# A change to a kernel

A Trainium2 kernel in raw Bass. Each change is traced through the code before it is run; then its result is given, and at the end why.

## The inputs

From the reference program:

~~~python
kernel_name = 'mk_seq_postln_d2_jaxref_r8_4cc7a8'
~~~

The reference program's inputs, by name, type and shape:

~~~text
L0_attn_hidden_states: float32 [1, 2048, 128]
L0_attn_qkv_w: float32 [384, 128]
L0_attn_q_norm_w: float32 [128]
L0_attn_k_norm_w: float32 [128]
L0_attn_lr_proj_w: float32 [12, 128]
L0_attn_lr_proj_b: float32 [12]
L0_attn_w0: float32 [4, 64, 32]
L0_attn_w1: float32 [4, 32, 64]
L0_attn_w2: float32 [4, 64, 32]
L0_ffn_router_w: float32 [8, 128]
L0_ffn_W1: float32 [8, 128, 512]
L0_ffn_b1: float32 [8, 512]
L0_ffn_W2: float32 [8, 512, 128]
L0_ffn_b2: float32 [8, 128]
L1_attn_Wq: float32 [128, 1024]
L1_attn_Wk: float32 [128, 1024]
L1_attn_Wv: float32 [128, 1024]
L1_attn_Wo: float32 [1024, 128]
L1_attn_bo: float32 [128]
L1_ffn_router_DE: float32 [128, 8]
L1_ffn_w1_eDF: float32 [8, 128, 352]
L1_ffn_w3_eDF: float32 [8, 128, 352]
L1_ffn_w2_eFD: float32 [8, 352, 128]
L1_ffn_ws1_DF: float32 [128, 352]
L1_ffn_ws3_DF: float32 [128, 352]
L1_ffn_ws2_FD: float32 [352, 128]
~~~

## The kernel

This version passes the check below. Parts that the changes do not touch are left out, as marked.

~~~python
from contextlib import ExitStack
import numpy as np
import concourse.bass as bass
import concourse.mybir as mybir
F32 = mybir.dt.float32
F32R = mybir.dt.float32r
BF16 = mybir.dt.bfloat16
I32 = mybir.dt.int32
U32 = mybir.dt.uint32
ALU = mybir.AluOpType
ACT = mybir.ActivationFunctionType
AX = mybir.AxisListType
P = 128
LN_EPS = 1e-5
TILE = 256
TP = TILE // P
CREDIT = 1000
# ... lines 18 to 26 left out
        self.book, self.name, self.n = book, name, n
# ... lines 28 to 38 left out
class Counter:
    def __init__(self, book, name, step, credit=CREDIT):
        self.book, self.name, self.step = book, name, step
# ... lines 42 to 46 left out
    def mark(self, instruction):
        instruction.then_inc(self.sem, self.step)
        self.count += self.step
        return Tick(self, self.count, self.book.loop)
class Queue:
    def __init__(self, book, name, engine):
        self.book, self.name, self.engine = book, name, engine
        self.counter = Counter(book, f"done_{name}", 1)
        self.seen = {}
    def wait(self, *ticks):
        for t in ticks:
            if t is None:
                continue
            loop, value = t.loop, t.value
            if loop is not None and not loop.open:
                value += (loop.n - 1) * loop.per(t.counter)
                loop = None
            key = (t.counter, loop)
            if self.seen.get(key, -1) >= value:
                continue
            self.seen[key] = value
            if loop is None:
                self.engine.wait_ge(t.counter.sem, value)
            else:
                self.engine.wait_ge(t.counter.sem, loop.index * loop.per(t.counter) + value)
    def done(self, instruction):
        return self.counter.mark(instruction)
class Book:
# ... lines 75 to 77 left out
        self.queues = [Queue(self, n, e) for n, e in (
            ("pe", nc.tensor), ("act", nc.scalar), ("dve", nc.vector), ("pool", nc.gpsimd), ("sp", nc.sync))]
        self.names = 0
    def dma(self, name, credit=CREDIT):
        return Counter(self, name, 16, credit)
# ... lines 83 to 94 left out
def bcast(ap, shape):
    return ap.to_broadcast(list(shape))
class Net:
    def __init__(self, nc, ctx, known, io):
        self.nc, self.ctx, self.io = nc, ctx, io
        self.book = Book(nc, ctx, known)
        self.PE, self.A, self.V, self.G, self.S = self.book.queues
        self.psum = ctx.enter_context(nc.psum_tensor("psum", [P, 8, 512], F32))
        self.scratch = None
    def note(self, key, tick):
        book = self.book
        book.events[book.loop.name][key] = tick
        book.found[("event", book.loop.name, key)] = (tick.counter.name, tick.value - tick.loop.start[tick.counter])
    def prev(self, key):
        book, loop = self.book, self.book.loop
        if ("event", loop.name, key) not in book.known:
            return None
# ... lines 112 to 121 stand in the diff
    def __init__(self, n, name):
        self.n, self.name, self.now = n, name, {}
    def get(self, key):
        if key in self.now:
            return self.now[key]
        if self.n.book.loop is not None:
            return self.n.prev(key)
        return self.n.book.events.get(self.name, {}).get(key)
    def put(self, key, tick):
        self.now[key] = tick
        if self.n.book.loop is not None:
            self.n.note(key, tick)
        return tick
# ... lines 135 to 143 left out
    nc, G = n.nc, n.G
    n.ident = n.sb("ident", [P, P])
# ... lines 146 to 148 left out
    n.before = n.sb("before", [P, P])
    n.eps = n.sb("eps", [P, 4])
# ... lines 151 to 155 left out
    def keep(t, pattern, base, mult, op=ALU.is_ge, fill=0.0):
# ... lines 157 to 170 left out
    for t, step, base in ((n.e_less, 1, -8), (n.steps, TILE, 0), (n.count, 1, 0)):
# ... lines 172 to 175 left out
HEADS, DH, HID, CHUNK = 4, 32, 64, 256
TPC = CHUNK // P
# ... lines 178 to 180 left out
def ttt_attention(n, x_all, y_all, stats, t_x):
    nc, io, PE, A, V, G, S, ps = n.nc, n.io, n.PE, n.A, n.V, n.G, n.S, n.psum
    NT = x_all.shape[1]
    NC = NT // TPC
    with ExitStack() as mem:
        sb = lambda name, shape, dt=F32: n.sb("t_" + name, shape, dt, mem)
        xT = sb("xT", [P, NT * P])
# ... lines 188 to 199 left out
        d_w = n.book.dma("ttt_weights")
        for dst, src in (
            (wraw[:, :, :], io["L0_attn_qkv_w"].rearrange("(a p) d -> p a d", p=P)),
            (lraw[:, :], io["L0_attn_lr_proj_w"]),
            (w02[:, 0], io["L0_attn_w0"].rearrange("h i d -> i h d")),
            (w02[:, 1], io["L0_attn_w2"].rearrange("h i d -> i h d")),
            (Wc[:, 2, :], io["L0_attn_w1"].rearrange("h o i -> (h o) i")),
            (nw[:, 0, :], io["L0_attn_q_norm_w"].rearrange("(a d) -> a d", a=1).to_broadcast([P, P])),
            (nw[:, 1, :], io["L0_attn_k_norm_w"].rearrange("(a d) -> a d", a=1).to_broadcast([P, P])),
# ... lines 209 to 214 stand in the diff
        nc.tensor.transpose(ps[:, 0, 384:396], lraw[:, :], n.ident[0:12, 0:12])
        for a in range(2):
            t = PE.done(nc.tensor.transpose(ps[:, 1, a * HID:(a + 1) * HID],
                                            w02[:, a].rearrange("i h d -> i (h d)"), n.ident[0:HID, 0:HID]))
        A.wait(t)
        A.done(nc.scalar.activation(wT[:, :], ps[:, 0, 0:384], ACT.Copy))
        t_wT = A.done(nc.scalar.activation(lwT[:, :], ps[:, 0, 384:396], ACT.Copy))
        V.wait(t, n.t_const)
        t_Wc = V.done(nc.vector.tensor_copy(Wc[:, 0:2, :], ps[:, 1, 0:2 * HID].rearrange("p (a i) -> p a i", a=2)))
        for k, (a, b, _) in enumerate(NS):
            n.t_aI = V.done(nc.vector.tensor_scalar(aI[:, k, :], n.ident[:, :], a / b, None, ALU.mult))
        V.wait(t_w)
# ... lines 227 to 229 left out
        NR = sb("NR", [P, 129])
        Wn = sb("Wn", [P, 3, HID])
        def row_norms(w, t_in, out, t_free):
            A.wait(t_in, t_free)
            t_sq = A.done(nc.scalar.activation(sqw[:, :, :], w[:, :, :], ACT.Square))
            PE.wait(t_sq, n.t_b3)
            t_s = PE.done(nc.tensor.matmul(ps[:, 3, 0:2 * HID], n.blocks[:, :], sqw[:, 0:2, :], start=True, stop=True))
            V.wait(t_sq)
            t_r = V.done(nc.vector.tensor_reduce(rs[:, 0:1], sqw[:, 2, :], AX.X, ALU.add))
            A.wait(t_s, t_r)
            t1 = A.done(nc.scalar.activation(out[:, 0:2 * HID], ps[:, 3, 0:2 * HID], ACT.Sqrt))
            return A.done(nc.scalar.activation(out[:, 128:129], rs[:, 0:1], ACT.Sqrt)), t1
        def blocks_of(m, t_w, *t_free):
            V.wait(t_w, *t_free)
            return V.done(nc.vector.tensor_tensor(WB[:, m, :, :], bcast(Wc[:, m, :].unsqueeze(1), [P, HEADS, HID]), n.mask4[:, :, :], ALU.mult))
        n.t_b3 = None
        V.wait(t_Wc)
        A.wait(t_w)
        t_N0, _ = row_norms(Wc, t_Wc, N0, None)
# ... lines 249 to 255 stand in the diff
        V.wait(k, t_lb)
        t_z = V.done(nc.vector.tensor_tensor(z[:, :].rearrange("p (a b) -> p a b", a=NT),
                                             ps[:, 2, 0:NT * 12].rearrange("p (a b) -> p a b", a=NT),
                                             bcast(lb[:, :].unsqueeze(1), [P, NT, 12]), ALU.add))
# ... lines 260 to 287 left out
        s2 = sb("s2", [P, 16])
        qTs, kTs, vTs = (sb(a, [P, CHUNK]) for a in ("qTs", "kTs", "vTs"))
# ... lines 290 to 296 stand in the diff
                lhs = xTs[:, t * P:(t + 1) * P]
                ev["p_qk"] = PE.done(nc.tensor.matmul(ps[:, 1, t * 256:(t + 1) * 256], lhs, wT[:, 0:256], start=True, stop=True))
                ev["used_xT"] = PE.done(nc.tensor.matmul(ps[:, 2, t * P:(t + 1) * P], lhs, wT[:, 256:384], start=True, stop=True))
            def weigh():
                k1, k2 = ev["p_qk"], ev["used_xT"]
                A.wait(k1, prev("s2"))
                ev["sq"] = A.done(nc.scalar.activation(sq[:, :, :].rearrange("p a b -> p (a b)"), ps[:, 1, :], ACT.Square))
                A.wait(k2, prev("turned"), prev("scaled"))
                ev["vv"] = A.done(nc.scalar.activation(vv[:, :, :].rearrange("p a b -> p (a b)"), ps[:, 2, 0:256], ACT.Copy))
                V.wait(ev["sq"], prev("turned"), prev("scaled"))
# ... lines 307 to 343 left out
            def transposes():
                PE.wait(ev["qk"], ev["vv"], *t_bank())
                for m in range(3):
                    for t in range(TPC):
                        src = vv[:, t, :] if m == 2 else qw[:, t, m * P:(m + 1) * P]
                        bank, at = ((0, 0), (0, 256), (2, 256))[m]
# ... lines 350 to 365 left out
        def prev(key):
            return n.prev(key) if n.book.loop is not None else n.book.events.get("scan", {}).get(key)
        def turn_w1():
            PE.wait(prev("WB2"), prev("y"))
            for g in range(2):
                t = PE.done(nc.tensor.transpose(ps[:, 7, g * P:(g + 1) * P],
                                                WB[:, 2, 2 * g:2 * g + 2, :].rearrange("p a b -> p (a b)"), n.ident[:, :]))
            return t
        def keep_w1(t):
            V.wait(t, prev("o"))
            return V.done(nc.vector.tensor_copy(W1T[:, :, :].rearrange("p a b -> p (a b)"), ps[:, 7, 0:256]))
        def forward_products(t_ready):
            PE.wait(prev("WB1"), t_ready, prev("X5"))
# ... lines 379 to 383 left out
            A.wait(t, prev("hq"))
# ... lines 385 to 388 left out
        def gate_job(t_q):
            G.wait(t_q, prev("o"))
# ... lines 391 to 393 left out
        def forward_output(t_h, t_w1t):
            PE.wait(t_h, t_w1t)
            for t in range(TPC):
                for g in range(2):
                    k = PE.done(nc.tensor.matmul(ps[:, 7, t * P:(t + 1) * P], hq[:, g * 256 + t * P:g * 256 + (t + 1) * P],
                                                 W1T[:, g, :], start=(g == 0), stop=(g == 1)))
            return k
        def residual(c, k):
            V.wait(k)
            yc = y_all[:, bass.ds(c * TPC, TPC), :]
            t_y = V.done(nc.vector.tensor_tensor(yc, ps[:, 7, 0:256].rearrange("p (a b) -> p a b", a=TPC),
                                                 x_all[:, bass.ds(c * TPC, TPC), :], ALU.add))
            V.wait(t_y)
            for t in range(TPC):
                t_st = V.done(nc.vector.bn_stats(stats[:, bass.ds(c * TPC + t, 1), :].rearrange("p a s -> p (a s)"),
                                                 y_all[:, bass.ds(c * TPC + t, 1), :].rearrange("p a d -> p (a d)")))
            return t_y, t_st
        def update(c):
# ... lines 412 to 415 left out
            PE.wait(prev("ready"))
            tk = [None] * 3
            for m, lhs in ((0, kTs), (1, kTs), (2, vTs)):
                PE.wait(prev(f"WB{m}"))
# ... lines 420 to 443 left out
            t_h = gate_job(t_qa)
            t_w1t = keep_w1(turn_w1())
            PE.wait(prev("X5"))
# ... lines 447 to 483 left out
            for it, (_, cb, cc) in enumerate(NS):
# ... lines 485 to 492 left out
                for m in range(3):
                    PE.wait(tAb[m])
                    tAA[m] = PE.done(nc.tensor.matmul(ps[:, 4 + m, P:2 * P], Ab[:, m, :], Ab[:, m, :], start=True, stop=True))
                    G.wait(tAb[m], prev("X5"))
# ... lines 497 to 513 left out
            t_Wn = V.done(nc.vector.scalar_tensor_tensor(Wn[:, :, :], ps[:, 4:7, 256:256 + HID], NS[-1][1], Wc[:, :, :], ALU.mult, ALU.add))
            n.note("X5", t_Wn)
            t_r, _ = row_norms(Wn, t_Wn, NR, None)
# ... lines 517 to 533 left out
            t_y, t_st = residual(c, k_o)
# ... lines 535 to 540 left out
            part()
        n.settle()
# ... lines 543 to 588 stand in the diff
    nc, V, G = n.nc, n.V, n.G
    NT, E = logits.shape[1:]
# ... lines 591 to 606 left out
def capacity(n, sb, logits, mx, hot, t_mx, t_hot, cap):
    nc, V, A, PE = n.nc, n.V, n.A, n.PE
    NT, E = hot.shape[1:]
    ps = n.psum
# ... lines 611 to 638 left out
    free = [None, None]
    for i in range(NT):
        s = i % 2
        V.wait(free[s])
# ... lines 643 to 655 left out
        free[s] = PE.done(k)
    V.wait(free[s], t_hot)
# ... lines 658 to 669 left out
def dispatch(n, sb, hot, t_hot, tiles, bank, slots, experts):
    nc, V, PE = n.nc, n.V, n.PE
    NT, E = hot.shape[1:]
    ps = n.psum
# ... lines 674 to 689 left out
    src, d = 0, 1
    while d < NT:
# ... lines 692 to 695 left out
        src, d = 1 - src, 2 * d
# ... lines 697 to 722 left out
    a = V.done(nc.vector.tensor_reduce(sl[:, :], pos[:, :, :], AX.X, ALU.add))
    V.wait(a)
    return V.done(nc.vector.tensor_copy(slots[:, :], sl[:, :])), t_te
def scatter(n, rows, x_all, slots, t_in, name):
    n.G.wait(*t_in)
    d = n.book.dma(name, 0)
# ... lines 729 to 747 stand in the diff
        self.x_rows, self.y_rows = (r.rearrange("(t p) d -> p t d", p=P) for r in (x_rows, y_rows))
        self.xt, self.xT, self.yT, self.yt = (sb("tile_" + a, [P, 2, TILE]) for a in ("x", "xT", "yT", "y"))
        self.bank_in, self.bank_out = bank_in, bank_out
        self.d_x = [n.book.dma(f"{name}_x{u}") for u in range(2)]
        self.d_y = [n.book.dma(f"{name}_y{u}") for u in range(2)]
    def load(self, t, u):
        n, c = self.n, self.c
        n.S.wait(c.get(f"in{u}"))
# ... lines 756 to 765 left out
    def turn_out(self, t, u):
# ... lines 767 to 775 left out
        n.S.wait(k)
        c.put(f"st{u}", self.d_y[u].mark(n.nc.sync.dma_start(
            self.y_rows[:, bass.ds(t * TP, TP), :], self.yt[:, u, :].rearrange("p (a d) -> p a d", a=TP))))
    def run(self, tiles, experts, prepare_up, prepare_down, up, down):
        def step(t, s, load=True, prep=True, out=True, dn=True):
# ... lines 781 to 802 left out
        step(0, 0, out=False, dn=False)
        step(1, 1, out=False)
        pairs = (tiles - 6) // 2
        self.c.loop(pairs, lambda i: [step(2 * i + 2 + u, u) for u in range(2)])
        for t in range(2 * pairs + 2, tiles + 2):
            if t < tiles:
                step(t, t % 2, t + 3 < tiles, t + 1 < tiles)
            else:
                self.turn_out(t - 2, t % 2)
# ... lines 812 to 818 stand in the diff
    NT = x_all.shape[1]
    cap = -(-NT * P * 5 // (4 * E))
# ... lines 821 to 840 stand in the diff
            nc.tensor.transpose(ps[:, 2, (c + 1) * E:(c + 2) * E], b1raw[:, c * P:(c + 1) * P], n.ident[0:E, 0:E])
        t = PE.done(nc.tensor.transpose(ps[:, 2, (FC + 1) * E:(FC + 2) * E], b2raw[:, :], n.ident[0:E, 0:E]))
        V.wait(t)
        t_rT = V.done(nc.vector.tensor_copy(rT[:, :], ps[:, 2, 0:E]))
# ... lines 845 to 851 stand in the diff
            t_xT = transpose_all(n, x_all, xT, t_x)
            PE.wait(t_b2)
            t_lg, logits = router(n, xT, rT[:, :], t_xT, 2)
            mx, hot, t_mx, t_hot = top_one(n, tb, logits, t_lg)
# ... lines 856 to 862 stand in the diff
        get, put = tl.c.get, tl.c.put
        S.wait(t_sc)
        V.wait(t_w, t_te)
        def prepare_up(e, u):
            V.wait(get(f"up{u}"))
            put(f"W1{u}", V.done(nc.vector.tensor_copy(W1s[:, u, :], W1[:, bass.ds(e * F, F)])))
# ... lines 869 to 874 left out
        def up(u):
            PE.wait(get(f"xT{u}"), get(f"W1{u}"), get(f"h{u}"))
            hp = ps[:, 2 * u:2 * u + 2, :].rearrange("p b t -> p (b t)")
            for c in range(FC):
                k = PE.done(nc.tensor.matmul(hp[:, c * TILE:(c + 1) * TILE], W1s[:, u, c * P:(c + 1) * P], tl.xT[:, u, :], start=True, stop=True))
                if c % 2:
                    A.wait(k, get(f"b1{u}"), get(f"dn{u}"))
                    for b in (c - 1, c):
                        r = A.done(nc.scalar.activation(h[:, u, b * TILE:(b + 1) * TILE], hp[:, b * TILE:(b + 1) * TILE], ACT.Relu,
                                                        bias=bs[:, u, b:b + 1]))
            put(f"up{u}", k)
            put(f"h{u}", r)
        def down(u):
            PE.wait(get(f"h{u}"), get(f"W2{u}"), get(f"yT{1 - u}"))
            for c in range(FC):
                k = nc.tensor.matmul(ps[:, 5, 0:TILE], W2s[:, u, c * P:(c + 1) * P], h[:, u, c * TILE:(c + 1) * TILE],
                                     start=(c == 0), stop=(c == FC - 1))
            put(f"dn{u}", PE.done(k))
# ... lines 893 to 903 stand in the diff
    D = 64
    QT = 512
    NU = T // QT
    pairs = io["L1_attn_Wq"].shape[1] // (2 * D)
    scale = 1.0 / float(np.sqrt(D))
    POOL = 704
    SLOT = ((0, 1), (2, 3))
    B_O, B_P, B_M = 4, 5, 6
# ... lines 912 to 919 stand in the diff
        Pb = sb("Pb", [P, 4, 2 * QT])
        acc = sb("acc", [P, 2, 2 * QT])
        Or = sb("Or", [P, 2, QT])
        On = sb("On", [P, QT])
        mx = sb("mx", [P, 2, 4, NU])
# ... lines 925 to 935 stand in the diff
            if n.book.loop is not None:
                return n.prev(key)
            return n.book.events.get("heads", {}).get(key)
        def put(key, tick):
            state[key] = tick
            if n.book.loop is not None:
# ... lines 942 to 958 stand in the diff
            k = PE.done(nc.tensor.matmul(ps[:, bank, :], Wk[:, par, h].rearrange("p a d -> p (a d)"), xT[:, at], start=True, stop=True))
            put(f"Wk{par}", k)
            A.wait(k, get(f"K{par}"))
            A.done(nc.scalar.activation(K1[:, par, h, at], ps[:, bank, :], ACT.Copy))
# ... lines 963 to 968 stand in the diff
            put(f"Kready{par}{h}", k)
        def values_job(par, qt, bank):
            PE.wait(get(f"dq{par}"), get(f"B{bank}"))
            for i in range(4):
                k = nc.tensor.matmul(ps[:, bank, i * P:(i + 1) * P], xT[:, (4 * qt + i) * P:(4 * qt + i + 1) * P], Wv[:, par, :], start=True, stop=True)
# ... lines 974 to 979 left out
        def queries_job(par, u, qt, h, bank):
            PE.wait(get(f"dq{par}"), get(f"B{bank}"))
# ... lines 982 to 987 left out
            k = A.done(nc.scalar.activation(full[D:P, :], ps[D:P, bank, :], ACT.Copy))
            put(f"B{bank}", k)
            G.wait(k, get("pool_last"))
            k = G.done(nc.gpsimd.tensor_tensor(M1[D:P, u, h, :], full[D:P, :], M1[D:P, u, h, :].bitcast(F32), ALU.subtract))
            put("full_read", put("pool_last", k))
# ... lines 993 to 999 stand in the diff
            put(f"mx{h}", V.done(nc.vector.tensor_reduce(mx[:, h, qc, quarter:quarter + 1], ps[:, bank, :], AX.X, ALU.max)))
            put(f"B{bank}", get(f"mx{h}"))
# ... lines 1002 to 1008 left out
        def row_job(u, h, bank):
            PE.wait(get(f"mx_read{h}"), get(f"B{bank}"))
            for qc in range(4):
                k = nc.tensor.matmul(ps[D:D + 1, bank, qc * P:(qc + 1) * P], nm[:, h, qc:qc + 1], n.ident[:, :], start=True, stop=True)
# ... lines 1013 to 1015 left out
            k = A.done(nc.scalar.activation(M2[D:D + 1, u, h, :], ps[D:D + 1, bank, :], ACT.Copy))
            put(f"B{bank}", k)
# ... lines 1018 to 1024 stand in the diff
                k = nc.tensor.matmul(ps[:, b[h], :], K2[0:D + 1, par, h, at], M2[0:D + 1, u, h, :], start=False, stop=True)
# ... lines 1026 to 1028 left out
            buf = step % 4
# ... lines 1030 to 1063 left out
        def sums_job(u, bank):
            PE.wait(get("addv"), get("addg"), get(f"B{bank}"))
# ... lines 1066 to 1068 left out
        def reciprocal_job(u, part, bank):
            at = slice(part * P, (part + 1) * P)
# ... lines 1071 to 1078 left out
        def output_job(par, qt, bank):
            PE.wait(get("On"), get(f"B{bank}"), get(f"do{par}"))
            k = PE.done(nc.tensor.matmul(ps[:, bank, :], Wo[:, par, :], On[:, :], start=True, stop=True))
            put("On_free", k)
            put(f"Wo{par}", k)
            yq = y_all[:, 4 * qt:4 * qt + 4, :]
            V.wait(k, get(f"y{qt}"))
# ... lines 1086 to 1100 stand in the diff
            for qt in range(NU):
                keys_job(0, qt, h, (6, 7, 0, 1)[qt])
        for k in range(8 * NU):
            max_job(0, 0, k, (2, 3, 6, 7)[k % 4])
            if k % 8 == 7:
                values_job(0, k // 8, 4 + k // 8 % 2)
# ... lines 1107 to 1115 stand in the diff
            units = 2 * NU
            for g in range(units):
                a, qt, u = g // NU, g % NU, g % 2
# ... lines 1119 to 1122 left out
                for kc in range(STEPS):
                    step = g * STEPS + kc
# ... lines 1125 to 1159 left out
                if qt == NU - 1:
                    put(f"K{a}", get(f"Klast{a}"))
                    if not last:
                        load_qkv(2 * i + a + 2, a)
                if qt == 0:
                    if not (last and a == 1):
# ... lines 1166 to 1174 stand in the diff
        state.clear()
        n.book.run("heads", pairs // 2 - 1, lambda i: (state.clear(), body(i, False)))
        state.clear()
        body(pairs // 2 - 1, True)
        sums_job(1, B_M + 1)
        for part in range(4):
# ... lines 1181 to 1199 stand in the diff
    FP, FL = FC * P, F - (FC - 1) * P
    NT = x_all.shape[1]
    tiles = n.tiles
    QT = 512
    with ExitStack() as mem:
        sb = lambda name, shape, dt=F32: n.sb("g_" + name, shape, dt, mem)
# ... lines 1206 to 1216 left out
        d_w = [n.book.dma(f"gated_weights{i}") for i in range(3)]
        S.wait(t_pad)
        full = (FC - 1) * P
        t_w = [None] * 3
        for part, dst, src in (
            (0, rT[:, :], io["L1_ffn_router_DE"]),
            (1, ws13[:, 0, 0:F], io["L1_ffn_ws1_DF"]), (1, ws13[:, 1, 0:F], io["L1_ffn_ws3_DF"]),
            (1, ws2[:, 0:FC - 1, :], io["L1_ffn_ws2_FD"][0:full, :].rearrange("(c p) d -> p c d", p=P)),
            (1, ws2[0:FL, FC - 1, :], io["L1_ffn_ws2_FD"][full:F, :]),
            (2, w13[:, :, 0, :], io["L1_ffn_w1_eDF"].rearrange("e p f -> p e f")),
            (2, w13[:, :, 1, :], io["L1_ffn_w3_eDF"].rearrange("e p f -> p e f")),
            (2, w2v[0:FL, :, FC - 1, :], io["L1_ffn_w2_eFD"][:, full:F, :].rearrange("e p d -> p e d")),
# ... lines 1229 to 1235 stand in the diff
            tb = lambda name, shape, dt=F32: n.sb("gr_" + name, shape, dt, tmp)
            gate = tb("gate", [P, NT])
            t_xT = transpose_all(n, x_all, xT, t_x)
            PE.wait(t_w[0])
            t_lg, logits = router(n, xT, rT[:, :], t_xT, 2)
# ... lines 1241 to 1244 left out
            t_xg = G.done(nc.gpsimd.tensor_tensor(xg[:, :, :], x_all[:, :, :], bcast(gate[:, :].unsqueeze(2), [P, NT, P]), ALU.mult))
            t_slots, t_te = dispatch(n, tb, hot, t_hot, tiles, 3, slots, experts)
            n.settle()
        t_sc = scatter(n, n.x_rows[1], xg, slots, (t_slots, t_xg, n.t_zero), "gated_scatter")
        sg = sb("sg", [P, FC, QT])
        hh = sb("hh", [P, FC, QT])
        def shared(i):
            PE.wait(n.prev("t"), n.prev("h"))
# ... lines 1253 to 1257 left out
            for c in range(FC):
                A.wait(ks[c], n.prev("h"))
# ... lines 1260 to 1263 left out
                V.wait(k, ks[FC + c], n.prev("down"))
                k = V.done(nc.vector.tensor_tensor(hh[:, c, :], ps[:, 3 + c, :], sg[:, c, :], ALU.mult))
            n.note("h", k)
            PE.wait(k, n.prev("y"))
# ... lines 1268 to 1273 left out
            at = bass.ds(i * 4, 4)
            n.note("y", V.done(nc.vector.tensor_tensor(y_all[:, at, :], ps[:, 6, :].rearrange("p (a d) -> p a d", a=4),
                                                       x_all[:, at, :], ALU.add)))
        PE.wait(t_w[1])
# ... lines 1278 to 1282 left out
        get, put = tl.c.get, tl.c.put
        S.wait(t_sc)
        V.wait(t_w[2], t_te)
# ... lines 1286 to 1291 left out
        def up(u):
            PE.wait(get(f"xT{u}"), get(f"w13{u}"), get("gated"))
            hp = ps[:, 0:6, :].rearrange("p b t -> p (b t)")
            at = [3 * u * 512 + b * TILE for b in range(6)]
# ... lines 1296 to 1305 left out
        def down(u):
# ... lines 1307 to 1309 left out
                                     start=(c == 0), stop=(c == FC - 1))
            put(f"dn{u}", PE.done(k))
# ... lines 1312 to 1318 stand in the diff
    with ExitStack() as ctx:
        n = Net(nc, ctx, known, io)
        NT = io["L0_attn_hidden_states"].shape[1] // P
        E = io["L0_ffn_W1"].shape[0]
        n.tiles = NT * P // TILE + E
        n.experts = E
        constants(n)
        x_all = n.sb("x_all", [P, NT, P])
        y_all = n.sb("y_all", [P, NT, P])
        stats = n.sb("stats", [P, NT, 6])
        n.mv = n.sb("mv", [P, NT, 2])
        n.sd = n.sb("sd", [P, NT])
        n.x_rows = [nc.dram_tensor(f"x_rows{i}", (n.tiles * TILE, P), F32, kind="Internal").ap() for i in range(2)]
        n.y_rows = [nc.dram_tensor(f"y_rows{i}", (n.tiles * TILE, P), F32, kind="Internal").ap() for i in range(2)]
# ... lines 1333 to 1341 left out
        src = io["L0_attn_hidden_states"] if not start else debug["x"]
        t_in = d_in.mark(nc.sync.dma_start(x_all[:, :, :], src.rearrange("b (t p) d -> p (b t) d", p=P)))
        n.V.wait(t_in)
        d = n.book.dma("dbg")
        def dump(name, src, t):
# ... lines 1347 to 1370 stand in the diff
        'L0_ffn_W2', 'L0_ffn_b2', 'L1_attn_Wq', 'L1_attn_Wk', 'L1_attn_Wv', 'L1_attn_Wo', 'L1_attn_bo',
        'L1_ffn_router_DE', 'L1_ffn_w1_eDF', 'L1_ffn_w3_eDF', 'L1_ffn_w2_eFD', 'L1_ffn_ws1_DF', 'L1_ffn_ws3_DF',
        'L1_ffn_ws2_FD']
def kernel(**inputs):
# ... lines 1375 to 1378 left out
    for _ in range(2):
        nc = _bacc.Bacc("TRN2", target_bir_lowering=False, num_devices=1)
        io = {name: nc.dram_tensor(f"in_{name}_dram", arrays[f"in_{name}_dram"].shape, F32, kind="ExternalInput").ap()
# ... lines 1382 to 1386 left out
~~~

## The check

Each version is built for the chip and then run in the instruction-level simulator with its race detector on. The run must end, and the outputs must be finite and agree with the reference within bounds. A version can fail by a data race, a semaphore race, a deadlock, NaN or inf, wrong values, a read of memory that it has not written, or a refusal by the build. The simulator fills memory that was never written with NaN and refuses most reads of bytes that still belong to an earlier tile.

## Change 1, to the kernel above

~~~diff
--- before.py
+++ after.py
@@ -112,10 +112,10 @@
         name, offset = book.known[("event", loop.name, key)]
         counter = next(c for c in book.counters if c.name == name)
         return Tick(counter, loop.start[counter] + offset - loop.per(counter), loop)
-    def settle(self, *queues):
+    def settle(self, *dmas):
         ticks = [Tick(q.counter, q.counter.count) for q in self.book.queues]
-        for q in queues or self.book.queues:
-            q.wait(*ticks)
+        for q in self.book.queues:
+            q.wait(*ticks, *dmas)
     def sb(self, name, shape, dt=F32, ctx=None):
         return (ctx or self.ctx).enter_context(self.nc.sbuf_tensor(name, shape, dt))
 class Carry:
@@ -209,6 +209,7 @@
             (lb[:, :], io["L0_attn_lr_proj_b"].rearrange("(a d) -> a d", a=1).to_broadcast([P, 12])),
         ):
             t_w = d_w.mark(nc.sync.dma_start(dst, src))
+        n.prefetch()
         PE.wait(t_w, n.t_const)
         for a in range(3):
             nc.tensor.transpose(ps[:, 0, a * P:(a + 1) * P], wraw[:, a, :], n.ident[:, :])
@@ -249,7 +250,7 @@
         V.wait(t_w)
         WB0 = {f"WB{m}": blocks_of(m, t_Wc) for m in range(3)}
         t_xT = transpose_all(n, x_all, xT, t_x, (4, 5, 6))
-        PE.wait(t_xT, t_wT)
+        PE.wait(*t_xT, t_wT)
         for i in range(NT):
             k = PE.done(nc.tensor.matmul(ps[:, 2, i * 12:(i + 1) * 12], xT[:, i * P:(i + 1) * P], lwT[:, :], start=True, stop=True))
         z, s_, w_, w2_, ac, lr = (sb(a, [P, NT * 12]) for a in ("z", "s_", "w_", "w2_", "ac", "lr"))
@@ -290,7 +291,7 @@
         k0s, k2s, v1s = (sb(f"{a}s", [P, TPC, P]) for a in ("k0", "k2", "v1"))
         def project(c, ev, prev, t_bank, t_used):
             def turn():
-                G.wait(prev("used_xT"), t_xT)
+                G.wait(prev("used_xT"), t_xT[-1])
                 ev["xTs"] = G.done(nc.gpsimd.tensor_copy(xTs[:, :], xT[:, bass.ds(c * CHUNK, CHUNK)]))
             def product(t):
                 PE.wait(ev["xTs"], t_wT, *t_bank())
@@ -543,46 +544,49 @@
         n.book.run("scan", NC - 1, update)
         t_q, t_qa = forward_products(prev("ready"))
         t_h = gate_job(t_qa)
-        return residual(NC - 1, forward_output(t_h, keep_w1(turn_w1())))[1]
-def row_stats(n, y_all, stats, t, eng_wait=True):
-    n.V.wait(t)
-    for i in range(y_all.shape[1]):
-        t = n.V.done(n.nc.vector.bn_stats(stats[:, i, :], y_all[:, i, :]))
-    return t
-def layer_norm(n, y_all, stats, t_stats, out):
+        t = residual(NC - 1, forward_output(t_h, keep_w1(turn_w1())))[1]
+        n.settle()
+        return lambda: [norm_group(n, g, y_all, stats, t, x_all, True) for g in range(NT // GROUP)]
+GROUP = 4
+def norm_group(n, g, y_all, stats, t, out, have_stats=False):
     nc, V, A = n.nc, n.V, n.A
-    NT = y_all.shape[1]
+    tiles = range(g * GROUP, (g + 1) * GROUP)
+    at = slice(g * GROUP, (g + 1) * GROUP)
     mv, sd = n.mv, n.sd
-    V.wait(t_stats)
-    for i in range(NT):
+    V.wait(t)
+    if not have_stats:
+        for i in tiles:
+            t = V.done(nc.vector.bn_stats(stats[:, i, :], y_all[:, i, :]))
+        V.wait(t)
+    for i in tiles:
         t = V.done(nc.vector.bn_aggr(mv[:, i, :], stats[:, i, :]))
     A.wait(t)
-    t = A.done(nc.scalar.activation(sd[:, :], mv[:, :, 1:2].rearrange("p a b -> p (a b)"), ACT.Sqrt, bias=n.eps[:, 1:2]))
+    t = A.done(nc.scalar.activation(sd[:, at], mv[:, at, 1:2].rearrange("p a b -> p (a b)"), ACT.Sqrt, bias=n.eps[:, 1:2]))
     V.wait(t)
-    t = V.done(nc.vector.reciprocal(sd[:, :], sd[:, :]))
+    t = V.done(nc.vector.reciprocal(sd[:, at], sd[:, at]))
     V.wait(t)
-    for i in range(NT):
-        t = V.done(nc.vector.tensor_scalar(out[:, i, :], y_all[:, i, :], mv[:, i, 0:1], sd[:, i:i + 1],
-                                           ALU.subtract, ALU.mult))
+    for i in tiles:
+        t = V.done(nc.vector.tensor_scalar(out[:, i, :], y_all[:, i, :], mv[:, i, 0:1], sd[:, i:i + 1], ALU.subtract, ALU.mult))
     return t
-def transpose_all(n, x_all, xT, t_x, banks=(0, 1)):
+def transpose_all(n, x_all, xT, t_x, banks=(0, 1), after=None):
     nc, PE, A = n.nc, n.PE, n.A
-    PE.wait(t_x)
     free = [None] * len(banks)
-    for g in range(x_all.shape[1] // 4):
+    ticks = []
+    for g in range(x_all.shape[1] // GROUP):
         k = g % len(banks)
-        PE.wait(free[k])
-        for i in range(4):
-            t = PE.done(nc.tensor.transpose(n.psum[:, banks[k], i * P:(i + 1) * P], x_all[:, 4 * g + i, :], n.ident[:, :]))
+        PE.wait(t_x[g], free[k])
+        for i in range(GROUP):
+            t = PE.done(nc.tensor.transpose(n.psum[:, banks[k], i * P:(i + 1) * P], x_all[:, GROUP * g + i, :], n.ident[:, :]))
         A.wait(t)
         free[k] = A.done(nc.scalar.activation(xT[:, g * 512:(g + 1) * 512], n.psum[:, banks[k], :], ACT.Copy))
-    return free[k]
+        ticks.append(free[k])
+    return ticks
 def router(n, xT, rT, t_in, bank):
     nc, PE = n.nc, n.PE
     E = rT.shape[1]
-    PE.wait(t_in)
     NT = xT.shape[1] // P
     for i in range(NT):
+        PE.wait(t_in[i // GROUP])
         t = PE.done(nc.tensor.matmul(n.psum[:, bank, i * E:(i + 1) * E], xT[:, i * P:(i + 1) * P], rT, start=True, stop=True))
     return t, n.psum[:, bank, 0:NT * E].rearrange("p (t e) -> p t e", e=E)
 def top_one(n, sb, logits, t_logits):
@@ -729,19 +733,19 @@
     for i in range(x_all.shape[1]):
         t = d.mark(n.nc.gpsimd.indirect_dma_start(rows, bass.IndirectOffsetOnAxis(slots[:, i:i + 1], 0), x_all[:, i, :], None))
     return t
-def gather_add(n, rows, got, slots, t_in, name, base, y_all, stats):
+def gather_norm(n, rows, got, slots, t_in, name, base, y_all, stats, out):
     n.G.wait(*t_in)
     NT = got.shape[1]
-    d = [n.book.dma(f"{name}{g}", 0) for g in range(NT // 4)]
-    ticks = [d[i // 4].mark(n.nc.gpsimd.indirect_dma_start(got[:, i, :], None, rows, bass.IndirectOffsetOnAxis(slots[:, i:i + 1], 0)))
+    d = [n.book.dma(f"{name}{g}", 0) for g in range(NT // GROUP)]
+    ticks = [d[i // GROUP].mark(n.nc.gpsimd.indirect_dma_start(got[:, i, :], None, rows, bass.IndirectOffsetOnAxis(slots[:, i:i + 1], 0)))
              for i in range(NT)]
-    for i in range(0, NT, 4):
-        n.V.wait(ticks[i + 3])
-        t = n.V.done(n.nc.vector.tensor_tensor(y_all[:, i:i + 4, :], base[:, i:i + 4, :], got[:, i:i + 4, :], ALU.add))
-        n.V.wait(t)
-        for k in range(4):
-            t = n.V.done(n.nc.vector.bn_stats(stats[:, i + k, :], y_all[:, i + k, :]))
-    return t
+    t_out = []
+    for g in range(NT // GROUP):
+        at = slice(g * GROUP, (g + 1) * GROUP)
+        n.V.wait(ticks[g * GROUP + GROUP - 1])
+        t = n.V.done(n.nc.vector.tensor_tensor(y_all[:, at, :], base[:, at, :], got[:, at, :], ALU.add))
+        t_out.append(norm_group(n, g, y_all, stats, t, out))
+    return t_out
 class Tiles:
     def __init__(self, n, sb, name, x_rows, y_rows, bank_in, bank_out):
         self.n, self.c = n, Carry(n, name)
@@ -812,7 +816,23 @@
                 if t == tiles:
                     down(1 - t % 2)
         return [self.c.get(f"st{u}") for u in range(2)]
-def relu_experts(n, x_all, y_all, stats, t_x):
+def relu_weights(n, mem):
+    io = n.io
+    E, _, F = io["L0_ffn_W1"].shape
+    n.relu_w = [n.sb("r_" + a, shape, F32, mem) for a, shape in (
+        ("W1", [P, E * F]), ("W2", [P, E * F]), ("b1raw", [E, F]), ("b2raw", [E, P]), ("rraw", [E, P]))]
+def relu_loads(n):
+    nc, io = n.nc, n.io
+    E = io["L0_ffn_W1"].shape[0]
+    W1, W2, b1raw, b2raw, rraw = n.relu_w
+    d_s, d_w = n.book.dma("relu_small"), n.book.dma("relu_weights")
+    for dst, src in ((rraw[:, :], io["L0_ffn_router_w"]), (b1raw[:, :], io["L0_ffn_b1"]), (b2raw[:, :], io["L0_ffn_b2"])):
+        t_s = d_s.mark(nc.sync.dma_start(dst, src))
+    for dst, src in ((W1[:, :].rearrange("p (e f) -> p e f", e=E), io["L0_ffn_W1"].rearrange("e p f -> p e f")),
+                     (W2[:, :].rearrange("p (g d) -> p g d", d=P), io["L0_ffn_W2"].rearrange("e (c p) d -> p (e c) d", p=P))):
+        t_w = d_w.mark(nc.sync.dma_start(dst, src))
+    n.relu_ready = t_s, t_w
+def relu_experts(n, x_all, y_all, stats, finish):
     nc, io, PE, A, V, G, S, ps = n.nc, n.io, n.PE, n.A, n.V, n.G, n.S, n.psum
     E, _, F = io["L0_ffn_W1"].shape
     FC = F // P
@@ -821,20 +841,12 @@
     tiles = n.tiles
     with ExitStack() as mem:
         sb = lambda name, shape, dt=F32: n.sb("r_" + name, shape, dt, mem)
-        W1 = sb("W1", [P, E * F])
-        W2 = sb("W2", [P, E * FC * P])
+        W1, W2, b1raw, b2raw, rraw = n.relu_w
+        t_s, t_w = n.relu_ready
+        t_x = finish()
         b1 = sb("b1", [P, E * FC])
-        b1raw = sb("b1raw", [E, F])
         b2 = sb("b2", [P, E])
-        b2raw = sb("b2raw", [E, P])
-        rraw = sb("rraw", [E, P])
         rT = sb("rT", [P, E])
-        d_s, d_w = n.book.dma("relu_small"), n.book.dma("relu_weights")
-        for dst, src in ((rraw[:, :], io["L0_ffn_router_w"]), (b1raw[:, :], io["L0_ffn_b1"]), (b2raw[:, :], io["L0_ffn_b2"])):
-            t_s = d_s.mark(nc.sync.dma_start(dst, src))
-        for dst, src in ((W1[:, :].rearrange("p (e f) -> p e f", e=E), io["L0_ffn_W1"].rearrange("e p f -> p e f")),
-                         (W2[:, :].rearrange("p (g d) -> p g d", d=P), io["L0_ffn_W2"].rearrange("e (c p) d -> p (e c) d", p=P))):
-            t_w = d_w.mark(nc.sync.dma_start(dst, src))
         PE.wait(t_s)
         nc.tensor.transpose(ps[:, 2, 0:E], rraw[:, :], n.ident[0:E, 0:E])
         for c in range(FC):
@@ -845,7 +857,7 @@
         t_b1 = V.done(nc.vector.tensor_copy(b1[:, :].rearrange("p (e c) -> p c e", c=FC),
                                             ps[:, 2, E:E + FC * E].rearrange("p (c e) -> p c e", c=FC)))
         t_b2 = V.done(nc.vector.tensor_copy(b2[:, :], ps[:, 2, (FC + 1) * E:(FC + 2) * E]))
-        slots, experts = sb("slots", [P, NT], U32), sb("experts", [1, tiles], I32)
+        slots, experts = n.slots, sb("experts", [1, tiles], I32)
         with ExitStack() as tmp:
             tb = lambda name, shape, dt=F32: n.sb("rr_" + name, shape, dt, tmp)
             xT = tb("xT", [P, NT * P])
@@ -856,7 +868,7 @@
             t_hot = capacity(n, tb, logits, mx, hot, t_mx, t_hot, cap)
             t_slots, t_te = dispatch(n, tb, hot, t_hot, tiles, 4, slots, experts)
             n.settle()
-        t_sc = scatter(n, n.x_rows[0], x_all, slots, (t_slots, t_x, n.t_zero), "relu_scatter")
+        t_sc = scatter(n, n.x_rows[0], x_all, slots, (t_slots, *t_x, n.t_zero), "relu_scatter")
         W1s, W2s, h = (sb(a, [P, 2, w]) for a, w in (("W1s", F), ("W2s", F), ("h", FC * TILE)))
         bs = sb("bs", [P, 2, FC + 1])
         tl = Tiles(n, sb, "relu_tiles", n.x_rows[0], n.y_rows[0], 4, 6)
@@ -893,11 +905,28 @@
             A.wait(get(f"dn{u}"), get(f"b2{u}"), get(f"out{u}"))
             put(f"yT{u}", A.done(nc.scalar.activation(tl.yT[:, u, :], ps[:, 5, 0:TILE], ACT.Identity, bias=bs[:, u, FC:FC + 1])))
         t_st = tl.run(tiles, experts, prepare_up, prepare_down, up, down)
-        got = sb("got", [P, NT, P])
-        t = gather_add(n, n.y_rows[0], got, slots, t_st, "relu_gather", x_all, y_all, stats)
-        n.settle()
-        return t
-def softmax_attention(n, x_all, y_all, stats, t_x):
+        n.settle(*t_st)
+        return lambda: gather_norm(n, n.y_rows[0], y_all, slots, t_st, "relu_gather", x_all, y_all, stats, x_all)
+def att_load_qkv(n, pair, par):
+    Wq, Wk, Wv, _, _ = n.att_w
+    cols = slice(pair * P, (pair + 1) * P) if isinstance(pair, int) else bass.ds(pair * P, P)
+    d = n.att_d[0][par]
+    for dst, name in ((Wq, "L1_attn_Wq"), (Wk, "L1_attn_Wk")):
+        for twice in range(2):
+            d.mark(n.nc.sync.dma_start(dst[:, par, :, twice, :], n.io[name][:, cols].rearrange("p (h d) -> p h d", h=2)))
+    return d.mark(n.nc.sync.dma_start(Wv[:, par, :], n.io["L1_attn_Wv"][:, cols]))
+def att_load_o(n, pair, par):
+    rows = slice(pair * P, (pair + 1) * P) if isinstance(pair, int) else bass.ds(pair * P, P)
+    return n.att_d[1][par].mark(n.nc.sync.dma_start(n.att_w[3][:, par, :], n.io["L1_attn_Wo"][rows, :]))
+def attention_weights(n):
+    D = 64
+    n.att_w = (*(n.sb(f"att_{a}", [P, 2, 2, 2, D]) for a in ("Wq", "Wk")),
+               *(n.sb(f"att_{a}", [P, 2, P]) for a in ("Wv", "Wo")), n.sb("att_b", [P, 1]))
+    n.att_d = [[n.book.dma(f"att_{a}{u}") for u in range(2)] for a in ("w", "wo")]
+def attention_loads(n):
+    n.t_bo = n.book.dma("att_bo").mark(n.nc.sync.dma_start(n.att_w[4][:, :], n.io["L1_attn_bo"].rearrange("(d a) -> d a", a=1)))
+    n.att_ready = {"dq0": att_load_qkv(n, 0, 0), "dq1": att_load_qkv(n, 1, 1), "do0": att_load_o(n, 0, 0), "do1": att_load_o(n, 0, 1)}
+def softmax_attention(n, x_all, y_all, stats, finish):
     nc, io, PE, A, V, G, S, ps = n.nc, n.io, n.PE, n.A, n.V, n.G, n.S, n.psum
     NT = x_all.shape[1]
     T = NT * P
@@ -912,8 +941,7 @@
     with ExitStack() as mem:
         sb = lambda name, shape, dt=F32: n.sb("a_" + name, shape, dt, mem)
         xT = sb("xT", [P, T])
-        Wq, Wk = (sb(a, [P, 2, 2, 2, D]) for a in ("Wq", "Wk"))
-        Wv, Wo = (sb(a, [P, 2, P]) for a in ("Wv", "Wo"))
+        Wq, Wk, Wv, Wo, bo = n.att_w
         K1, K2 = (sb(a, [P, 2, 2, T], F32R) for a in ("K1", "K2"))
         M1, M2 = (sb(a, [P, 2, 2, QT], F32R) for a in ("M1", "M2"))
         Vb = sb("Vb", [P, 2, NT, P])
@@ -925,11 +953,8 @@
         nm = sb("nm", [P, 2, 4])
         rec = sb("rec", [P, QT])
         full = sb("full", [P, QT])
-        bo = sb("bo", [P, 1])
-        d_q = [n.book.dma(f"att_w{u}") for u in range(2)]
-        d_o = [n.book.dma(f"att_wo{u}") for u in range(2)]
-        d_b = n.book.dma("att_bo")
-        state = {}
+        d_q, d_o = n.att_d
+        state = dict(n.att_ready)
         def get(key):
             if key in state:
                 return state[key]
@@ -942,17 +967,11 @@
                 n.note(key, tick)
             return tick
         def load_qkv(pair, par):
-            cols = slice(pair * P, (pair + 1) * P) if isinstance(pair, int) else bass.ds(pair * P, P)
             S.wait(get(f"Wq{par}"), get(f"Wk{par}"), get(f"Wv{par}"))
-            for dst, name in ((Wq, "L1_attn_Wq"), (Wk, "L1_attn_Wk")):
-                for twice in range(2):
-                    d_q[par].mark(nc.sync.dma_start(dst[:, par, :, twice, :],
-                                                    io[name][:, cols].rearrange("p (h d) -> p h d", h=2)))
-            put(f"dq{par}", d_q[par].mark(nc.sync.dma_start(Wv[:, par, :], io["L1_attn_Wv"][:, cols])))
+            put(f"dq{par}", att_load_qkv(n, pair, par))
         def load_o(pair, par):
-            rows = slice(pair * P, (pair + 1) * P) if isinstance(pair, int) else bass.ds(pair * P, P)
             S.wait(get(f"Wo{par}"))
-            put(f"do{par}", d_o[par].mark(nc.sync.dma_start(Wo[:, par, :], io["L1_attn_Wo"][rows, :])))
+            put(f"do{par}", att_load_o(n, pair, par))
         def keys_job(par, qt, h, bank):
             at = slice(qt * QT, (qt + 1) * QT)
             PE.wait(get(f"dq{par}"), get(f"B{bank}"))
@@ -963,6 +982,7 @@
             A.wait(get("full_read"))
             k = A.done(nc.scalar.activation(full[0:D, :], ps[0:D, bank, :], ACT.Copy))
             put(f"B{bank}", k)
+            put(f"Khigh{par}{h}", k)
             G.wait(k, get(f"K{par}"), get("pool_last"))
             k = G.done(nc.gpsimd.tensor_tensor(K2[0:D, par, h, at], full[0:D, :], K1[0:D, par, h, at].bitcast(F32), ALU.subtract))
             put("full_read", put("pool_last", k))
@@ -993,7 +1013,7 @@
             put(f"Q{u}{h}", k)
         def max_job(par, u, k, bank):
             h, qc, quarter = k // 16, (k % 16) // 4, k % 4
-            PE.wait(get(f"Q{u}{h}"), get(f"Kready{par}{h}"), get(f"B{bank}"))
+            PE.wait(get(f"Q{u}{h}"), get(f"Khigh{par}{h}"), get(f"B{bank}"))
             t = PE.done(nc.tensor.matmul(ps[:, bank, :], M1[:, u, h, qc * P:(qc + 1) * P],
                                          K1[:, par, h, quarter * QT:(quarter + 1) * QT], start=True, stop=True))
             V.wait(t, get(f"mx_read{h}"))
@@ -1018,7 +1038,7 @@
             put(f"M2ready{u}{h}", k)
         def scores(step, par, u, kc):
             b = SLOT[step % 2]
-            PE.wait(get(f"slot{step % 2}"), get(f"M2ready{u}0"), get(f"M2ready{u}1"), get(f"Kready{par}1"))
+            PE.wait(get(f"slot{step % 2}"), get(f"M2ready{u}0"), get(f"M2ready{u}1"), get(f"Kready{par}0"), get(f"Kready{par}1"))
             for h in range(2):
                 at = slice(kc * P, (kc + 1) * P)
                 nc.tensor.matmul(ps[:, b[h], :], K1[:, par, h, at], M1[:, u, h, :], start=True, stop=False)
@@ -1086,15 +1106,12 @@
             k = V.done(nc.vector.tensor_tensor(yq, ps[:, bank, :].rearrange("p (a d) -> p a d", a=4), yq, ALU.add))
             put(f"B{bank}", k)
             put(f"y{qt}", k)
-        t_b = d_b.mark(nc.sync.dma_start(bo[:, :], io["L1_attn_bo"].rearrange("(d a) -> d a", a=1)))
-        load_qkv(0, 0)
-        load_qkv(1, 1)
-        load_o(0, 0)
-        t_one = G.done(nc.gpsimd.memset(K2[D:D + 1, :, :, :].bitcast(F32), 1.0))
-        A.wait(t_b, t_x)
-        t_y = A.done(nc.scalar.activation(y_all[:, :, :], bcast(bo[:, :].unsqueeze(2), [P, NT, P]), ACT.Copy))
+        t_one = V.done(nc.vector.memset(K2[D:D + 1, :, :, :].bitcast(F32), 1.0))
+        t_x = finish()
+        V.wait(n.t_bo, *t_x)
+        V.done(nc.vector.tensor_copy(y_all[:, :, :], bcast(bo[:, :].unsqueeze(2), [P, NT, P])))
         t_xT = transpose_all(n, x_all, xT, t_x, (0, 1, 2, 3))
-        PE.wait(t_xT)
+        PE.wait(*t_xT)
         for h in range(2):
             queries_job(0, 0, 0, h, 4 + h)
         for h in range(2):
@@ -1107,9 +1124,6 @@
             if k == 20:
                 max_row_job(0, 0, 0)
         max_row_job(0, 1, 1)
-        n.settle()
-        ready = dict(state)
-        state.clear()
         STEPS = NT
         MAX_AT = [(kc, point) for kc in range(3, 14) for point in range(3)]
         def body(i, last):
@@ -1166,9 +1180,7 @@
                         load_o(2 * i + a + 1, 1 - a)
         V.done(nc.vector.memset(acc[:, 1, :], 1.0))
         V.done(nc.vector.memset(Or[:, 1, :], 0.0))
-        S.wait(ready["dq0"])
-        k = d_o[1].mark(nc.sync.dma_start(Wo[:, 1, :], io["L1_attn_Wo"][0:P, :]))
-        PE.wait(k)
+        PE.wait(get("do1"))
         n.settle()
         scores(0, 0, 0, 0)
         n.settle()
@@ -1181,19 +1193,22 @@
             reciprocal_job(1, part, B_M + 1)
         normalise_job(1)
         output_job(1, NU - 1, B_P)
-        for qt in range(NU):
-            PE.wait(get(f"y{qt}"))
-            for i in range(4):
-                k = PE.done(nc.tensor.transpose(ps[:, qt, i * P:(i + 1) * P], y_all[:, 4 * qt + i, :], n.ident[:, :]))
-            at = slice(4 * qt, 4 * qt + 4)
-            V.wait(k)
-            t = V.done(nc.vector.tensor_tensor(y_all[:, at, :], ps[:, qt, :].rearrange("p (a d) -> p a d", a=4), x_all[:, at, :], ALU.add))
-            V.wait(t)
-            for i in range(4 * qt, 4 * qt + 4):
-                t = V.done(nc.vector.bn_stats(stats[:, i, :], y_all[:, i, :]))
+        ready = [get(f"y{qt}") for qt in range(NU)]
         n.settle()
-        return t
-def gated_experts(n, x_all, y_all, stats, t_x):
+        return lambda: attention_norm(n, x_all, y_all, stats, ready)
+def attention_norm(n, x_all, y_all, stats, ready):
+    nc, PE, V, ps = n.nc, n.PE, n.V, n.psum
+    t_out = []
+    for qt, t_y in enumerate(ready):
+        PE.wait(t_y)
+        for i in range(GROUP):
+            k = PE.done(nc.tensor.transpose(ps[:, qt, i * P:(i + 1) * P], y_all[:, GROUP * qt + i, :], n.ident[:, :]))
+        at = slice(GROUP * qt, GROUP * qt + GROUP)
+        V.wait(k)
+        t = V.done(nc.vector.tensor_tensor(y_all[:, at, :], ps[:, qt, :].rearrange("p (a d) -> p a d", a=GROUP), x_all[:, at, :], ALU.add))
+        t_out.append(norm_group(n, qt, y_all, stats, t, x_all))
+    return t_out
+def gated_experts(n, x_all, y_all, stats, finish):
     nc, io, PE, A, V, G, S, ps = n.nc, n.io, n.PE, n.A, n.V, n.G, n.S, n.psum
     E, _, F = io["L1_ffn_w1_eDF"].shape
     FC = -(-F // P)
@@ -1229,7 +1244,8 @@
             *((2, w2v[:, :, c, :], io["L1_ffn_w2_eFD"][:, c * P:(c + 1) * P, :].rearrange("e p d -> p e d")) for c in range(FC - 1)),
         ):
             t_w[part] = d_w[part].mark(nc.sync.dma_start(dst, src))
-        slots, experts = sb("slots", [P, NT], U32), sb("experts", [1, tiles], I32)
+        t_x = finish()
+        slots, experts = n.slots, sb("experts", [1, tiles], I32)
         xT = sb("xT", [P, NT * P])
         xg = sb("xg", [P, NT, P])
         with ExitStack() as tmp:
@@ -1312,7 +1328,7 @@
             A.wait(get(f"dn{u}"), get(f"out{u}"))
             put(f"yT{u}", A.done(nc.scalar.activation(tl.yT[:, u, :], ps[:, 7, 0:TILE], ACT.Copy)))
         t_st = tl.run(tiles, experts, prepare_up, prepare_down, up, down)
-        t = gather_add(n, n.y_rows[1], xg, slots, (*t_st, t_sc), "gated_gather", y_all, y_all, stats)
+        t = gather_norm(n, n.y_rows[1], xg, slots, (*t_st, t_sc), "gated_gather", y_all, y_all, stats, x_all)
         n.settle()
         return t
 def program(nc, known, io, out, debug=None, start=0):
@@ -1347,24 +1363,28 @@
             if debug and name in debug:
                 n.S.wait(t)
                 n.S.wait(d.mark(nc.sync.dma_start(debug[name].rearrange("(t p) d -> p t d", p=P), src[:, :, :])))
-        if start < 1:
-            t = ttt_attention(n, x_all, y_all, stats, t_in)
-            dump("y1", y_all, t)
-            t_in = layer_norm(n, y_all, stats, t, x_all)
-            dump("x1", x_all, t_in)
-        n.settle()
-        if start < 2:
-            t = relu_experts(n, x_all, y_all, stats, t_in)
-            t_in = layer_norm(n, y_all, stats, t, x_all)
-            dump("x2", x_all, t_in)
+        n.slots = n.sb("slots", [P, NT], U32)
+        attention_weights(n)
+        n.prefetch = lambda: (relu_loads(n), attention_loads(n))
+        groups = range(NT // GROUP)
+        finish = lambda: [t_in for _ in groups]
+        with ExitStack() as relu_mem:
+            relu_weights(n, relu_mem)
+            if start < 1:
+                finish = ttt_attention(n, x_all, y_all, stats, finish())
+            else:
+                n.prefetch()
+            if start < 2:
+                finish = relu_experts(n, x_all, y_all, stats, finish)
         if start < 3:
-            t = softmax_attention(n, x_all, y_all, stats, t_in)
-            t_in = layer_norm(n, y_all, stats, t, x_all)
-            dump("x3", x_all, t_in)
-        t = gated_experts(n, x_all, y_all, stats, t_in)
-        t_in = layer_norm(n, y_all, stats, t, x_all)
-        n.S.wait(t_in, n.t_zero)
-        n.S.wait(d.mark(nc.sync.dma_start(out.rearrange("b (t p) d -> p (b t) d", p=P), x_all[:, :, :])))
+            finish = softmax_attention(n, x_all, y_all, stats, finish)
+        t = gated_experts(n, x_all, y_all, stats, finish)
+        d_out = n.book.dma("out")
+        for g in groups:
+            n.S.wait(t[g], n.t_zero)
+            t_out = d_out.mark(nc.sync.dma_start(out.rearrange("b (g a p) d -> g p (b a) d", p=P, a=GROUP)[g],
+                                                 x_all[:, g * GROUP:(g + 1) * GROUP, :]))
+        n.S.wait(t_out)
         return n.book.found
 _INS = ['L0_attn_hidden_states', 'L0_attn_qkv_w', 'L0_attn_q_norm_w', 'L0_attn_k_norm_w', 'L0_attn_lr_proj_w',
         'L0_attn_lr_proj_b', 'L0_attn_w0', 'L0_attn_w1', 'L0_attn_w2', 'L0_ffn_router_w', 'L0_ffn_W1', 'L0_ffn_b1',
~~~

### Trace

1. Hunks in order.
 - `settle` now takes DMA ticks, and every queue waits for them.
 - ttt calls `n.prefetch()` after its own weight DMAs. `t_xT` becomes a list, unpacked for PE and indexed `[-1]` for G.
 - ttt settles and returns a lambda. `norm_group` works on 4 tiles of `mv`, `sd`, `stats` and `out`. `transpose_all` and `router` take a tick per group.
 - `gather_norm` joins gather, add and norm.
 - relu weights move to `n.relu_w`, and `slots` becomes `n.slots`. The relu `got` buffer becomes `y_all`.
 - Attention weights move to `n.att_w`, their counters to `n.att_d`, and the ready ticks to `n.att_ready`.
 - `max_job` waits for `Khigh` (ACT) instead of `Kready` (Pool). `scores` also waits for `Kready{par}0`.
 - The `K2` row memset and the bias fill of `y_all` move to V. One settle, the `state.clear()` beside it and the separate load of `Wo[:, 1]` go.
 - `attention_norm` uses banks 0 to 3 inside gated. The output goes out in four DMAs on `d_out`.

2. Sizes. `(6, 7, 0, 1)[qt]` over `range(NU)` gives NU = 4, NT = 16 and four groups. `hp` in relu spans two banks, 1024 columns = FC*256, so FC = 4 and F = 512. W2 `[P, E*F]` equals the old `[P, E*FC*P]`. Attention weights take 2048+2048+1024+1024+4 bytes, only moved as far as attention is concerned. Ttt, relu and gated now carry them too, and ttt carries the relu weights as well. Ttt's total cannot be formed from the printed lines. The contexts stay nested: `relu_mem` encloses ttt's and relu's `mem`.

3. Prefetch. Can a DMA land in memory still in use? `relu_w` and `att_w` are allocated before ttt and overlap none of its buffers. Any temporaries inside `constants` are left out. The first readers are `PE.wait(t_s)`, `V.wait(t_w, t_te)`, PE's waits for `dq0`, `dq1`, `do0` and `do1`, and `V.wait(n.t_bo, ...)`. `att_w0` gets 5 DMAs, 80 increments, and `dq0` is the tick of the fifth. The Trainium skill (DMA page) says only the full count means landed, and each wait asks for the full total. Closed.

4. Ttt norm. `n.settle()` precedes the lambda, so all stats are complete. For group 0, V aggregates tiles 0..3, `A.wait(t)`, Sqrt on `sd[:, 0:4]`, `V.wait`, reciprocal, `V.wait`, then `tensor_scalar`. Each same-engine dependence has a semaphore wait. A write of `sd` in a later layer follows the settles between layers, so V's old scalar reads are over. Groups touch disjoint columns.

5. `transpose_all` in relu, banks (0, 1). g=0 waits `t_x[0]`; g=2 waits `t_x[2]` and `free[0]`. The returned list holds ACT ticks in rising order, so `t_xT[-1]` covers all of xT. Router tile 5 waits `t_in[1]`. Bank 2 was last read by V for `t_b2`, and `PE.wait(t_b2)` stands before the router. The raw-weight transposes into bank 2 follow ttt's settle, and the norm uses no PSUM.

6. Relu gather into `y_all`. Who last touched it? V's norm of ttt read it, and `n.settle(*t_st)` makes G wait for V. The y_rows stores are in `t_st`. Is the scatter's DMA read of x_all over before V overwrites x_all? `S.wait(t_sc)` precedes the tile loads, whose results feed the stores in `t_st`, so the chain closes. Group g waits `ticks[4g+3]`, the full 64 on its own counter. The add is in place over `y_all`, followed by stats after `V.wait(t)`. `n.slots` is read by these DMAs, which V waits for before gated's dispatch rewrites it.

7. Memory of the relu phase is reused by attention. `W1`, `yt` and the rest are free only after all engines and the final stores; `settle(*t_st)` supplies both. V's memset of `K2[D:D+1]` comes after it. It starts at partition 64 on the same bitcast view as before, and VectorE may write SBUF there.

8. Bias fill. `V.wait(n.t_bo, *t_x)` orders it after the norm's reads of `y_all` and after the bias DMA. The source is `[P,1,1]` broadcast to `[P,16,128]`, legal as a stepped read. The next toucher is `output_job`, also on V: is the read-after-write covered? The `n.settle()` before `scores` makes V wait for its own counter, and the same settle covers `t_one`.

9. `Khigh`. `max_job` reads M1 and K1 only. In `keys_job` ACT writes `K1[:, par, h, at]`, then `full[0:D]`, whose tick is `Khigh`. The Trainium skill (PSUM page) says the ScalarE queue is strict FIFO, with increments on instruction completion, so that tick covers K1. For h=0 the last `put` is qt=3, covering all quarters. `Khigh` is put where `Kready` is put, so `prev` resolves for the same iteration. K2, written by Pool, is read in `scores`, which waits for both heads' `Kready`. Without the added head 0 wait the lost dependence might matter; it is there.

10. The removed clear and settle. State is kept until the `state.clear()` before `book.run`. `scores(0,0,0,0)` finds genuine earlier ticks and no `slot0`. `acc` and `Or` memsets touch buffers with no previous user in this phase, and the settle follows. `do1` comes from `att_load_o(n, 0, 1)`, finite rows for the dummy product with `Or` = 0, and PE waits for it. In the loop, `prev("do1")` is start + 16 - 16 = start in trip 0, and start + 16 in trip 1. `prev("dq1")` is start + 80 - 80 in trip 0. In the last body, `load_qkv` is skipped by `if not last`. `S.wait(ready["dq0"])` is gone; S reloads par 0 only after PE's `Wq0`, `Wk0`, `Wv0` ticks, which follow PE's wait on `dq0`.

11. `attention_norm`. PE transposes y group qt into bank qt and V reads it after k, while PE goes on to bank qt+1. `y_all` is overwritten only after that transpose. Then `transpose_all` writes bank 0 after `t_x[0]` and bank 1 after `t_x[1]`, each later than V's read of that bank. The router's bank 2 and dispatch's bank 3 come after PE has waited `t_x[3]`. Queue cycle? PE's attention transposes wait only on `ready`, V waits on PE, ACT's Sqrt on V, and the later PE transposes on V. No cycle. Gated buffers are allocated after softmax's settle, and the lambda uses none of the freed ones.

12. Gated end. The gather goes into `xg` after `t_sc`, and base and destination are `y_all`. `x_all` is overwritten after Pool's and V's reads (tmp settle; the shared adds run on V, and later tile work orders them). Output DMA g waits `t[g]`, and the last wait is the full count of four. The rearrange `(b a)` merges a size-1 `b` (one batch) with an unmatched stride. Could the builder refuse it? `mv[:, :, 1:2].rearrange("p a b -> p (a b)")` already merges stride 2 with a size-1 dim, so unit dims are tolerated at least there.

13. Unseen places: hidden uses of `t_x` or `t_xT` as single ticks, hidden `settle(queue)` calls, and ttt's SBUF sum. No printed line shows a fault in them. The riskiest new access is the relu gather into `y_all` after relu's buffers are released, closed by `n.settle(*t_st)` and `n.V.wait(ticks[g * GROUP + GROUP - 1])`. Next is the K1 read in `max_job`, closed by the ACT tick put as `Khigh`. The forecast is a pass.

Verdict before the run: it passes the check (chance of passing: 87 in 100).

### Result

The version passed the check.

## Why change 1 passed

A near version failed with a data race:

~~~text
RaceCondition: Single-core race (core 0)
WRITE(a_K2) without proper synchronization with prior op READ(r_tile_y) that updates relu_tiles_y0 to 1128, but this WRITE only waited on relu_tiles_y0 >= 1112. The prior op is SDMA packets on HWDGE queue of SP (qSPDynamicHW) engines 0,1,2,3,4,5,6,7,8,9,10,11,12,13,14,15 (#57 on engine 0).
Prior Instruction I-2664 :  SP DMACopy wait:S[done_act]>=1450 out=[dt.float32@y_rows0_set+458752:[[128, 128], [16384, 2], [1, 128]]] in=[dt.float32@r_tile_y_set:[[512, 128], [128, 2], [1, 128]]] queue=qSPDynamicHW mode=Copy oob_is_err=True cce_op=AluOpType.bypass single_packet=False ant_dge_precooked=True  update:S[relu_tiles_y0]+=16
[cut]
~~~

From that version to this one:

~~~diff
--- before.py
+++ after.py
@@ -113,8 +113,8 @@
         counter = next(c for c in book.counters if c.name == name)
         return Tick(counter, loop.start[counter] + offset - loop.per(counter), loop)
-    def settle(self, *queues):
+    def settle(self, *dmas):
         ticks = [Tick(q.counter, q.counter.count) for q in self.book.queues]
-        for q in queues or self.book.queues:
-            q.wait(*ticks)
+        for q in self.book.queues:
+            q.wait(*ticks, *dmas)
     def sb(self, name, shape, dt=F32, ctx=None):
         return (ctx or self.ctx).enter_context(self.nc.sbuf_tensor(name, shape, dt))
@@ -906,5 +906,5 @@
             put(f"yT{u}", A.done(nc.scalar.activation(tl.yT[:, u, :], ps[:, 5, 0:TILE], ACT.Identity, bias=bs[:, u, FC:FC + 1])))
         t_st = tl.run(tiles, experts, prepare_up, prepare_down, up, down)
-        n.settle()
+        n.settle(*t_st)
         return lambda: gather_norm(n, n.y_rows[0], y_all, slots, t_st, "relu_gather", x_all, y_all, stats, x_all)
 def att_load_qkv(n, pair, par):
~~~

The easiest place to break is SBUF reuse between relu and attention. The last `y_rows` stores read `tile_y` by DMA, and attention's buffers then take that space.

In the code, such a store is counted only by `self.d_y[u].mark(...)`. The `done_` counters that `settle` collects never include it. Waiting for every queue counter therefore shows that the store's input was ready, not that the store has finished reading.

`finish()` is now called after `t_one = V.done(nc.vector.memset(K2[D:D + 1, :, :, :].bitcast(F32), 1.0))`, so the wait `n.G.wait(*t_in)` inside the gather comes too late for that write. `n.settle(*t_st)` makes every queue, V included, wait for both final store ticks before the relu context closes.

The near version had plain `n.settle()`. Its message names a write of `a_K2` against the read of `r_tile_y` by I-2664. That store raises `relu_tiles_y0` to 1128, while the writer had waited only for 1112, one DMA of 16 short. The writing instruction is not printed; it is likely this memset.

The deciding rule comes from the skill's DMA page and from the message: only the full completion count shows that a DMA is done with its bytes. In the old kernel the gather's `n.G.wait(*t_in)`, V's waits on its ticks and a later `n.settle()` all stood before attention.

On a chip. No chip run of this version is shown, and a pass in the simulator leaves that open.

The trace in hindsight. Step 7 decided it: it found that the relu buffers are free only after the final stores and that `settle(*t_st)` supplies this before the `K2` memset.

Step 13 attaches that line to the wrong access. It calls the "relu gather into `y_all`" the riskiest, "closed by `n.settle(*t_st)`". The gather writes no released buffer and has its own `n.G.wait(*t_in)` with the same ticks. The access that needs the store ticks in the settle is the write of `K2`.

The recounts hold: 5 DMAs give 80, four gathers give 64, and `do1` waits for start, then start + 16.

The pass settles the doubts about the `(b a)` rearrange and ttt's SBUF space, and it shows no fault from hidden uses of `t_x`, `t_xT` or `settle`. Steps 2, 3 and 13 touched left-out lines.

To carry over. When a change moves the wait on final DMA stores into a later callback, check that every engine which writes the reused SBUF is first ordered after those stores' completion, for example by a wait for their own full counts or for something issued after such a wait, since engine counters alone do not cover them.
